# A change to a kernel

A Trainium2 kernel in Tile for eight cores. Each change is traced through the code before it is run; then its result is given, and at the end why.

## The inputs

From the reference program:

~~~python
kernel_name = 'mk_recurrent_d1_jaxref_r4_863e00'
~~~

The reference program's inputs, by name, type and shape, before any split over the cores:

~~~text
L0_attn_src: bfloat16 [4, 2048, 256]
L0_attn_Wq: bfloat16 [256, 1024]
L0_attn_bq: bfloat16 [1024]
L0_attn_Wk: bfloat16 [256, 1024]
L0_attn_bk: bfloat16 [1024]
L0_attn_Wv: bfloat16 [256, 1024]
L0_attn_bv: bfloat16 [1024]
L0_attn_Wo: bfloat16 [1024, 256]
L0_attn_bo: bfloat16 [256]
L0_attn_W1: bfloat16 [256, 1024]
L0_attn_b1: bfloat16 [1024]
L0_attn_W2: bfloat16 [1024, 256]
L0_attn_b2: bfloat16 [256]
L0_attn_g1: bfloat16 [256]
L0_attn_be1: bfloat16 [256]
L0_attn_g2: bfloat16 [256]
L0_attn_be2: bfloat16 [256]
L0_ffn_w_gate: bfloat16 [704, 256]
L0_ffn_w_up: bfloat16 [704, 256]
L0_ffn_w_down: bfloat16 [256, 704]
~~~

## The kernel

This version passes the check below.

~~~python
from contextlib import ExitStack
from concourse import bass, mybir
from concourse.masks import make_identity
F32 = mybir.dt.float32
BF16 = mybir.dt.bfloat16
F16 = mybir.dt.float16
ALU = mybir.AluOpType
ACTF = mybir.ActivationFunctionType
AX = mybir.AxisListType
NT = 8
D = 256
HD = 1024
FF = 1024
INNER = 704
NB = 44
GROUPS = [list(range(8))]
I16 = mybir.dt.int16
def input_shard_spec():
    return {
        "L0_attn_src": (("core_a", "core_b"), "hbm", None),
        "L0_ffn_w_gate": (("core_a", "core_b", "hbm"), None),
        "L0_ffn_w_up": (("core_a", "core_b", "hbm"), None),
        "L0_ffn_w_down": (("core_a", "core_b", "hbm"), None),
    }
def kernel(tc, ins, outs):
    nc = tc.nc
    V, A, P, T, S = nc.vector, nc.scalar, nc.gpsimd, nc.tensor, nc.sync
    src = ins["L0_attn_src"]
    out = outs[0]
    pid = V.partition_id()
    def row(name):
        return ins[name][:].rearrange("(o n) -> o n", o=1)
    with (
        tc.manual_schedule(),
        tc.sbuf_pool(name="const", bufs=1) as cp,
        tc.sbuf_pool(name="work", bufs=2) as wp,
        tc.psum_pool(name="pbig", bufs=2) as pb,
        ExitStack() as es,
    ):
        p1_cm = tc.sbuf_pool(name="p1", bufs=1)
        p1 = p1_cm.__enter__()
        x_sb = cp.tile([128, NT, D], BF16, name="x_sb")
        xv = src.rearrange("a (p t) d -> (a p) t d", p=128)
        S.dma_start(out=x_sb[:, 0:4, :], in_=xv[:, 0:4, :])
        bq1 = p1.tile([32, 2, 32], BF16, name="bq1")
        A.dma_start(out=bq1[:, 0, :], in_=ins["L0_attn_bk"][:].rearrange("(p n) -> p n", p=32))
        A.dma_start(out=bq1[:, 1, :], in_=ins["L0_attn_bq"][:].rearrange("(p n) -> p n", p=32))
        wk = p1.tile([128, 2, HD], BF16, name="wk")
        A.dma_start(out=wk[:], in_=ins["L0_attn_Wk"].rearrange("(k p) n -> p k n", p=128))
        rk = p1.tile([128, HD], BF16, name="rk", tag="rr", bufs=2)
        A.dma_start(out=rk[:], in_=ins["L0_attn_Wk"][255:256, :].to_broadcast([128, HD]))
        S.dma_start(out=x_sb[:, 4:8, :], in_=xv[:, 4:8, :])
        wgu = p1.tile([88, 2, D], BF16, name="wgu")
        S.dma_start(out=wgu[:, 0, :], in_=ins["L0_ffn_w_gate"][:, :])
        S.dma_start(out=wgu[:, 1, :], in_=ins["L0_ffn_w_up"][:, :])
        wd = p1.tile([32, INNER], BF16, name="wd")
        S.dma_start(out=wd[:], in_=ins["L0_ffn_w_down"][:, :])
        wq = p1.tile([128, 2, HD], BF16, name="wq")
        S.dma_start(out=wq[:], in_=ins["L0_attn_Wq"].rearrange("(k p) n -> p k n", p=128))
        rq = p1.tile([128, HD], BF16, name="rq", tag="rr", bufs=2)
        S.dma_start(out=rq[:], in_=ins["L0_attn_Wq"][255:256, :].to_broadcast([128, HD]))
        ident = cp.tile([128, 128], BF16, name="ident")
        make_identity(nc, ident[:])
        mhalf = cp.tile([128, 8], F32, name="mhalf")
        P.memset(mhalf[:], -0.5)
        mone = cp.tile([128, 1], F32, name="mone")
        P.memset(mone[:], -1.0)
        xb = p1.tile([128, NT, D], BF16, name="xb")
        P.memset(xb[:, :, 255:256], 1.0)
        pg_cm = tc.psum_pool(name="pg", bufs=1)
        pg = pg_cm.__enter__()
        zt = cp.tile([128, 512], BF16, name="zt")
        V.memset(zt[:], 0.0)
        def keep_warm(ps, n):
            for _ in range(n):
                T.matmul(ps, zt[:, 0:128], zt[:], start=True, stop=True)
        st6 = cp.tile([128, NT, 6], F32, name="st6")
        mv = cp.tile([128, NT, 2], F32, name="mv")
        rstd = cp.tile([128, NT], F32, name="rstd")
        nmr = cp.tile([128, NT], F32, name="nmr")
        ve = cp.tile([128, NT], F32, name="ve")
        x16 = cp.tile([128, NT, D], F16, name="x16")
        xT = p1.tile([128, 2, 1024], BF16, name="xT")
        def ln0_stats(t0, n):
            bs = slice(t0, t0 + n)
            for t in range(t0, t0 + n):
                V.bn_stats(out=st6[:, t, :], in_=x_sb[:, t, :])
            for t in range(t0, t0 + n):
                V.bn_aggr(out=mv[:, t, :], in_=st6[:, t, :])
            V.tensor_scalar(ve[:, bs], mv[:, bs, 1], 1e-5, None, ALU.add)
            P.tensor_tensor(rstd[:, bs], ve[:, bs], mhalf[:, 0:n], ALU.pow)
        def ln0_xb(t):
            V.tensor_scalar(xb[:, t, 0:255], x_sb[:, t, 0:255], mv[:, t, 0:1], rstd[:, t : t + 1], ALU.subtract, ALU.mult)
        def ln0_xT(t):
            tp = pg.tile([128, 2, 2, 128], BF16, name="tp", tag="pt", bufs=2)
            for i in range(2):
                for k in range(2):
                    T.transpose(tp[:, k, i, :], xb[:, t + i, k * 128 : (k + 1) * 128], ident[:])
            A.copy(xT[:, :, t * 128 : t * 128 + 256], tp[:].rearrange("p k t n -> p k (t n)"))
        def fold(eng, w, r, brow):
            eng.tensor_tensor(w[:, 0, :], w[:, 0, :], r[:], ALU.subtract)
            eng.tensor_tensor(w[0:127, 1, :], w[0:127, 1, :], r[0:127, :], ALU.subtract)
            S.dma_start(out=w[127:128, 1, :], in_=brow)
        kvbd = p1.tile([128, 8, 128], BF16, name="kvbd")
        ksbd = p1.tile([128, 8, 16], BF16, name="ksbd")
        hs1 = p1.tile([128, 16], BF16, name="hs1")
        hsel = p1.tile([128, 8, 128], BF16, name="hsel")
        tmask = p1.tile([128, NT], BF16, name="tmask")
        ones_r = cp.tile([1, 128], BF16, name="ones_r")
        g2h = cp.tile([128, D], BF16, name="g2h")
        be2h = cp.tile([128, D], BF16, name="be2h")
        hqs = [cp.tile([128, 768], BF16, name=f"hq{i}") for i in range(2)]
        onehot = p1.tile([128, 2], BF16, name="onehot")
        ident16 = cp.tile([128, 128], F16, name="ident16")
        def pool_consts():
            P.tensor_copy(ident16[:], ident[:])
            P.memset(onehot[:], 0.0)
            P.affine_select(out=onehot[:], in_=onehot[:], compare_op=ALU.not_equal, fill=1.0, base=-127, pattern=[[0, 2]], channel_multiplier=1)
            V.memset(kvbd[:], 0.0)
            V.memset(ksbd[:], 0.0)
            P.memset(hs1[:], 0.0)
            for q in range(8):
                P.affine_select(out=hs1[:], in_=hs1[:], compare_op=ALU.not_equal, fill=1.0, base=-16 * q, pattern=[[-1, 16]], channel_multiplier=1)
            P.tensor_copy(hsel[:].rearrange("p c (i d) -> p (c i) d", i=2), hs1[:].unsqueeze(2).to_broadcast([128, 16, 64]))
        def pool_consts2():
            P.memset(tmask[:], 1.0)
            P.affine_select(out=tmask[:], in_=tmask[:], compare_op=ALU.is_ge, fill=0.0, base=0, pattern=[[-16, NT]], channel_multiplier=1)
            P.affine_select(out=tmask[:], in_=tmask[:], compare_op=ALU.is_ge, fill=0.0, base=15, pattern=[[16, NT]], channel_multiplier=-1)
            P.memset(ones_r[:], 1.0)
            for h in hqs:
                P.memset(h[:, 704:768], 0.0)
        pool_consts()
        ln0_stats(0, 2)
        V.tensor_scalar(bq1[:], bq1[:], 1.0, None, ALU.add)
        warm = pg.tile([128, 512], F32, name="warm", tag="pt", bufs=2)
        keep_warm(warm[:], 11)
        ln0_stats(2, 2)
        ln0_xb(0)
        ln0_xb(1)
        ln0_xT(0)
        pool_consts2()
        fold(V, wk, rk, bq1[:, 0, :])
        ln0_xb(2)
        ln0_xb(3)
        ln0_xT(2)
        ln0_stats(4, 4)
        wv = p1.tile([128, 2, HD], BF16, name="wv")
        S.dma_start(out=wv[:], in_=ins["L0_attn_Wv"].rearrange("(k p) n -> p k n", p=128))
        rv = p1.tile([128, HD], BF16, name="rv", tag="rr", bufs=2)
        S.dma_start(out=rv[:], in_=ins["L0_attn_Wv"][255:256, :].to_broadcast([128, HD]))
        wo = p1.tile([128, 8, D], BF16, name="wo")
        S.dma_start(out=wo[:], in_=ins["L0_attn_Wo"].rearrange("(c p) n -> p c n", p=128))
        w1 = cp.tile([128, 2, FF], BF16, name="w1")
        S.dma_start(out=w1[:], in_=ins["L0_attn_W1"].rearrange("(k p) n -> p k n", p=128))
        w2 = cp.tile([128, 8, D], BF16, name="w2")
        S.dma_start(out=w2[:], in_=ins["L0_attn_W2"].rearrange("(c p) n -> p c n", p=128))
        def row_bcast(name):
            t = cp.tile([128, D], BF16, name="rb_" + name)
            S.dma_start(out=t[:], in_=row(name).to_broadcast([128, D]))
            return t
        g2_r = row_bcast("L0_attn_g2")
        be2_r = row_bcast("L0_attn_be2")
        bo_1 = cp.tile([1, D], BF16, name="bo_1")
        S.dma_start(out=bo_1[:], in_=row("L0_attn_bo"))
        b2_1 = cp.tile([1, D], BF16, name="b2_1")
        S.dma_start(out=b2_1[:], in_=row("L0_attn_b2"))
        cols = cp.tile([128, 12], BF16, name="cols")
        colf = cp.tile([128, 12], F32, name="colf")
        with nc.allow_non_contiguous_dma(reason="small vectors"):
            S.dma_start(out=cols[:, 0:2], in_=ins["L0_attn_g1"][:].rearrange("(k p) -> p k", p=128))
            S.dma_start(out=cols[:, 2:4], in_=ins["L0_attn_be1"][:].rearrange("(k p) -> p k", p=128))
            S.dma_start(out=cols[:, 4:12], in_=ins["L0_attn_b1"][:].rearrange("(k p) -> p k", p=128))
        GT = p1.tile([128, 2, HD], BF16, name="GT")
        g_ps = [None, None]
        qT = cp.tile([128, 8, 1024], BF16, name="qT")
        def elu1(dst, ps):
            e = wp.tile([128, 1024], BF16, name="e", tag="e")
            A.activation(e[:], ps, ACTF.Exp, bias=mone[:])
            V.scalar_tensor_tensor(dst, e[:], 1.0, ps, ALU.min, ALU.max)
        def k_mm(u):
            h, p = divmod(u, 4)
            kp = pb.tile([128, 2, 512], F32, name="kp", tag="big")
            for i in range(2):
                t = 2 * p + i
                for k in range(2):
                    T.matmul(kp[:, i, :], xT[:, k, t * 128 : (t + 1) * 128], wk[:, k, h * 512 : (h + 1) * 512], start=(k == 0), stop=(k == 1))
            return kp
        def k_elu(kp):
            kb = wp.tile([128, 2, 512], BF16, name="kb", tag="kb")
            elu1(kb[:].rearrange("p i n -> p (i n)"), kp[:].rearrange("p i n -> p (i n)"))
            return kb
        def k_g(u, kb):
            h, p = divmod(u, 4)
            if p == 0:
                g_ps[h] = pg.tile([128, 2, 512], F32, name="g", tag="g")
            for i in range(2):
                for m in range(2):
                    T.matmul(g_ps[h][:, m, :], xb[:, 2 * p + i, m * 128 : (m + 1) * 128], kb[:, i, :], start=(p == 0 and i == 0), stop=(p == 3 and i == 1))
        def g_out(h):
            if h == 0:
                A.copy(GT[:, :, 0:512], g_ps[0][:])
            else:
                A.copy(GT[:, 0, 512:1024], g_ps[1][:, 0, :])
                V.tensor_copy(GT[:, 1, 512:1024], g_ps[1][:, 1, :])
        def scale_of(am, sc, rs, src3):
            return [
                lambda: V.tensor_reduce(am, src3, AX.X, ALU.max, apply_absolute_value=True),
                lambda: V.tensor_scalar(sc, am, 1.0 / 6.0, 1e-12, ALU.mult, ALU.max),
                lambda: V.reciprocal(rs, sc),
            ]
        def round_c(sq, vf):
            A.copy(sq, vf)
        def round_c2(sq):
            return [
                lambda: V.tensor_scalar(sq.bitcast(I16), sq.bitcast(I16), 0x7F80, None, ALU.bitwise_and),
                lambda: V.tensor_scalar(sq, sq, 1.0, 96.0, ALU.max, ALU.mult),
            ]
        def run(*ls):
            ls = [list(l) for l in ls]
            while any(ls):
                for l in ls:
                    if l:
                        l.pop(0)()
        wguq = p1.tile([88, 2, 16, 16], F16, name="wguq")
        wdq = p1.tile([32, 16, NB], BF16, name="wdq")
        class WQ:
            def __init__(self, tag, parts, n, src3, perm):
                nblk = n // 16
                self.parts, self.n, self.nblk, self.src3, self.perm = parts, n, nblk, src3, perm
                self.am = p1.tile([parts, nblk], F32, name="wam" + tag)
                self.sc = p1.tile([parts, nblk], F32, name="wsc" + tag)
                self.rs = p1.tile([parts, nblk], F32, name="wrs" + tag)
                self.v = wp.tile([parts, n], F32, name="wv" + tag, tag="hv")
                self.sq = wp.tile([parts, n], BF16, name="wsq" + tag, tag="hsq")
                self.tb = wp.tile([parts, n], BF16, name="wtb" + tag, tag="htb")
            def s1(self):
                return scale_of(self.am[:], self.sc[:], self.rs[:], self.src3) + [
                    lambda: V.tensor_scalar(self.rs[:], self.rs[:], 1.0 - 2.0 ** -14, None, ALU.mult),
                    lambda: P.tensor_tensor(self.perm(self.v), self.src3, self.rs[:].unsqueeze(2).to_broadcast([self.parts, self.nblk, 16]), ALU.mult),
                ]
            def s2(self):
                return round_c2(self.sq[:]) + [lambda: P.tensor_tensor(self.tb[:], self.v[:], self.sq[:], ALU.add)]
            def s3(self):
                V.tensor_tensor(self.tb[:], self.tb[:], self.sq[:], ALU.subtract)
        qgu = WQ("gu", 88, 512, wgu[:].rearrange("p a (b j) -> p (a b) j", j=16), lambda v: v[:].rearrange("p (a j b) -> p a b j", a=2, j=16))
        qd = WQ("d", 32, INNER, wd[:].rearrange("p (b j) -> p b j", j=16), lambda v: v[:].rearrange("p (j b) -> p b j", j=16))
        wguT = p1.tile([128, 4, 88], F16, name="wguT")
        wdT = p1.tile([128, 6, 32], BF16, name="wdT")
        wguG = p1.tile([128, 8, 4, 88], F16, name="wguG")
        wdG = p1.tile([128, 8, 6, 32], BF16, name="wdG")
        kvx = p1.tile([128, 528], BF16, name="kvx")
        def w_s4():
            qgu.s3()
            qd.s3()
            for a in range(2):
                P.tensor_tensor(
                    wguq[:, a], qgu.tb[:].rearrange("p (a j b) -> p a j b", a=2, j=16)[:, a],
                    qgu.sc[:, a * 16 : a * 16 + 16].unsqueeze(1).to_broadcast([88, 16, 16]), ALU.mult)
            P.tensor_tensor(wdq[:], qd.tb[:].rearrange("p (j b) -> p j b", j=16), qd.sc[:].unsqueeze(1).to_broadcast([32, 16, NB]), ALU.mult)
            P.memset(wdT[:, 5, :], 0.0)
        def w_s5():
            tpw = pg.tile([128, 4, 128], F16, name="tpw", tag="pt", bufs=2)
            wguq_f = wguq[:].rearrange("p a j b -> p a (j b)")
            for a in range(2):
                for k in range(2):
                    T.transpose(tpw[:, a * 2 + k, 0:88], wguq_f[:, a, k * 128 : (k + 1) * 128], ident16[0:88, 0:88])
            A.copy(wguT[:], tpw[:, :, 0:88])
            tpd = pg.tile([128, 6, 32], BF16, name="tpd", tag="pt", bufs=2)
            wdq_f = wdq[:].rearrange("p j b -> p (j b)")
            for c in range(6):
                w = min(128, INNER - c * 128)
                T.transpose(tpd[:w, c, :], wdq_f[:, c * 128 : c * 128 + w], ident[0:32, 0:32])
            A.copy(wdT[:, 0:5, :], tpd[:, 0:5, :])
            A.copy(wdT[0:64, 5, :], tpd[0:64, 5, :])
            with tc.collective(replica_groups=GROUPS, shared_outs=[wguG[:], wdG[:]], sems=2) as cc:
                r0, r1 = cc.sems
                i0 = cc.remote_dma_broadcast_einops(
                    wguG[:].rearrange("p r a n -> p r (a n)"), wguT[:].rearrange("p a n -> p (a n)"),
                    remote_sem=r0, repeat="R p f -> S p R f")
                i1 = cc.remote_dma_broadcast_einops(
                    wdG[:].rearrange("p r c n -> p r (c n)"), wdT[:].rearrange("p c n -> p (c n)"),
                    remote_sem=r1, repeat="R p f -> S p R f")
                cc.wait_inc(r0, i0, acquire=[wguG[:]])
                cc.wait_inc(r1, i1, acquire=[wdG[:]])
        xqT = p1.tile([128, 2, 1024], F16, name="xqT")
        class XQ:
            def __init__(self, t0):
                self.t0 = t0
            def s1(self):
                t0 = self.t0
                self.xf = xf = wp.tile([128, 2, D], F32, name="xf", tag="xf")
                self.am = wp.tile([128, 32], F32, name="xam", tag="xam")
                self.sc = wp.tile([128, 32], F32, name="xsc", tag="xsc")
                self.rs = rs = wp.tile([128, 32], F32, name="xrs", tag="xrs")
                self.sch = wp.tile([128, 32], F16, name="xsch", tag="xsch", bufs=3)
                self.v = v = wp.tile([128, 2, 16, 16], F32, name="xv", tag="xv")
                for t in range(t0, t0 + 2):
                    A.activation(xf[:, t - t0, :], x_sb[:, t, :], ACTF.Identity, bias=nmr[:, t : t + 1], scale=rstd[:, t : t + 1])
                xs = xf[:].rearrange("p t (b j) -> p (t b) j", j=16)
                def mul(t):
                    P.tensor_tensor(
                        v[:, t].rearrange("p j b -> p b j"), xs[:, t * 16 : t * 16 + 16, :],
                        rs[:, t * 16 : t * 16 + 16].unsqueeze(2).to_broadcast([128, 16, 16]), ALU.mult)
                return scale_of(self.am[:], self.sc[:], rs[:], xs) + [
                    lambda: V.tensor_copy(self.sch[:], self.sc[:]), lambda: mul(0), lambda: mul(1),
                    lambda: P.tensor_copy(x16[:, t0 : t0 + 2, :], xf[:]),
                ]
            def s2(self):
                self.sq = wp.tile([128, 512], BF16, name="xsq", tag="xsq")
                self.tb = wp.tile([128, 512], BF16, name="xtb", tag="xtb")
                vf = self.v[:].rearrange("p t j b -> p (t j b)")
                round_c(self.sq[:], vf)
                return round_c2(self.sq[:]) + [lambda: P.tensor_tensor(self.tb[:], vf, self.sq[:], ALU.add)]
            def s3(self):
                tb = self.tb
                xq = wp.tile([128, 2, 256], F16, name="xq", tag="xq")
                def mul(t):
                    V.tensor_tensor(
                        xq[:, t, :].rearrange("p (j b) -> p j b", j=16), tb[:].rearrange("p (t j b) -> p t j b", t=2, j=16)[:, t],
                        self.sch[:, t * 16 : t * 16 + 16].unsqueeze(1).to_broadcast([128, 16, 16]), ALU.mult)
                def tr():
                    self.tp = tp = pm.tile([128, 2, 2, 128], F16, name="tp16", tag="m")
                    for t in range(2):
                        for k in range(2):
                            T.transpose(tp[:, k, t, :], xq[:, t, k * 128 : (k + 1) * 128], ident16[:])
                return [lambda: V.tensor_tensor(tb[:], tb[:], self.sq[:], ALU.subtract), lambda: mul(0), lambda: mul(1), tr]
            def s4(self):
                t0 = self.t0
                A.copy(xqT[:, :, t0 * 128 : t0 * 128 + 256], self.tp[:].rearrange("p k t n -> p k (t n)"))
        xqs = [XQ(2 * i) for i in range(4)]
        def wq_fold():
            fold(P, wq, rq, bq1[:, 1, :])
        def pool_late():
            P.tensor_copy(colf[:], cols[:])
            P.tensor_scalar(g2h[:], g2_r[:], 0.5, 0.0, ALU.mult, ALU.add)
            P.tensor_scalar(be2h[:], be2_r[:], 0.5, 0.0, ALU.mult, ALU.add)
        def wv_fold():
            fold(V, wv, rv, row("L0_attn_bv"))
        def xb_pair(t):
            ln0_xb(t)
            ln0_xb(t + 1)
            ln0_xT(t)
        def nmr_all():
            V.scalar_tensor_tensor(nmr[:], mv[:, :, 0], -1.0, rstd[:], ALU.mult, ALU.mult)
        def w_s2():
            for q in (qgu, qd):
                round_c(q.sq[:], q.v[:])
            run(qgu.s2(), qd.s2())
        def q_mm(c):
            qp = pb.tile([128, 1024], F32, name="qp", tag="big")
            for k in range(2):
                for th in range(2):
                    ts_ = slice(th * 512, th * 512 + 512)
                    T.matmul(qp[:, ts_], wq[:, k, c * 128 : (c + 1) * 128], xT[:, k, ts_], start=(k == 0), stop=(k == 1))
            return qp
        kvG = wp.tile([128, 8, 528], BF16, name="kvG", tag="h1")
        def kv_send():
            ks_ps = pm.tile([128, 8, 2], F32, name="ks", tag="m")
            for c in range(8):
                T.matmul(ks_ps[:, c, :], GT[:, 1, c * 128 : (c + 1) * 128], onehot[:], start=True, stop=True)
            kvp = [pm.tile([128, 4, 128], F32, name="kv", tag="m") for _ in range(2)]
            for c in range(8):
                cs = slice(c * 128, (c + 1) * 128)
                for k in range(2):
                    T.matmul(kvp[c // 4][:, c % 4, :], wv[:, k, cs], GT[:, k, cs], start=(k == 0), stop=(k == 1))
            V.tensor_copy(kvx[:, 512:528].bitcast(F32), ks_ps[:, :, 0])
            for i in range(2):
                dst = kvx[:, i * 256 : i * 256 + 256].rearrange("p (c d) -> p c d", c=4)
                V.tensor_copy(dst[0:64], kvp[i][0:64, :, 0:64])
                A.copy(dst[64:128], kvp[i][64:128, :, 64:128])
            with tc.collective(replica_groups=GROUPS, shared_outs=[kvG[:]], sems=1) as cc:
                (r0,) = cc.sems
                i0 = cc.remote_dma_broadcast_einops(kvG[:], kvx[:], remote_sem=r0, repeat="R p f -> S p R f")
                cc.wait_inc(r0, i0, acquire=[kvG[:]])
        base = nc.vector.snap((pid // 2) * 2)
        M = cp.tile([128, 8, D], BF16, name="M")
        def kv_recv():
            kva = p1.tile([128, 528], BF16, name="kva")
            kvb = p1.tile([128, 528], BF16, name="kvb")
            V.tensor_copy(kva[:], kvG[:, bass.ds(base, 1), :].rearrange("p o f -> p (o f)"))
            V.tensor_copy(kvb[:], kvG[:, bass.ds(base + 1, 1), :].rearrange("p o f -> p (o f)"))
            a3 = kva[:, 0:512].rearrange("p (c d) -> p c d", c=8)
            b3 = kvb[:, 0:512].rearrange("p (c d) -> p c d", c=8)
            ka = kva[:, 512:528].bitcast(F32)
            kb_ = kvb[:, 512:528].bitcast(F32)
            for hh in range(2):
                ps = slice(hh * 64, hh * 64 + 64)
                V.tensor_tensor(kvbd[ps, :, hh * 64 : hh * 64 + 64], a3[ps], b3[ps], ALU.add)
                kd = ksbd[:].rearrange("p c h -> p (c h)")[ps, hh : hh + 127 : 18]
                V.tensor_tensor(kd, ka[ps], kb_[ps], ALU.add)
        def m_mm():
            for c0 in range(0, 8, 2):
                m_ps = pm.tile([128, 2, D], F32, name="mps", tag="m")
                for c in range(2):
                    T.matmul(m_ps[:, c, :], kvbd[:, c0 + c, :], wo[:, c0 + c, :], start=True, stop=True)
                A.copy(M[:, c0 : c0 + 2, :], m_ps[:])
        extras = {
            0: [lambda: xb_pair(4), wq_fold], 1: [lambda: xb_pair(6), nmr_all, lambda: run(qgu.s1())], 2: [lambda: run(qd.s1())],
            3: [lambda: run(xqs[0].s1())], 4: [w_s2, lambda: g_out(0)], 5: [wv_fold, lambda: run(xqs[0].s2())],
            6: [w_s4, lambda: run(xqs[1].s1())], 7: [w_s5],
            8: [kv_send, lambda: run(xqs[1].s2(), xqs[0].s3(), xqs[2].s1())], 9: [xqs[0].s4],
            10: [lambda: run(xqs[2].s2(), xqs[1].s3(), xqs[3].s1()), pool_late], 11: [xqs[1].s4, kv_recv],
            12: [lambda: run(xqs[3].s2(), xqs[2].s3()), m_mm], 13: [xqs[2].s4], 14: [lambda: run(xqs[3].s3())], 15: [xqs[3].s4],
        }
        ups = {}
        def unit_mm(u):
            if u < 16:
                ups[u] = k_mm(u) if u < 8 else q_mm(u - 8)
        unit_mm(0)
        unit_mm(1)
        for u in range(16):
            if u < 8:
                kb = k_elu(ups[u])
                if u == 7:
                    unit_mm(9)
                    k_g(u, kb)
                    g_out(1)
                    w_s5()
                    pg_cm.__exit__(None, None, None)
                    pm = es.enter_context(tc.psum_pool(name="pm", bufs=4))
                    continue
                for f in extras[u]:
                    f()
                unit_mm(u + 2)
                k_g(u, kb)
            else:
                elu1(qT[:, u - 8, :], ups[u][:])
                unit_mm(u + 2)
                warm = pm.tile([128, 512], F32, name="warm", tag="m")
                keep_warm(warm[:], 2)
                for f in extras[u]:
                    f()
        gs = cp.tile([128, NT, D], BF16, name="gs")
        gb = cp.tile([128, NT, D], BF16, name="gb")
        class Tile:
            def __init__(self, t):
                self.t = t
            def gate(self):
                t = self.t
                self.gp = pb.tile([128, 2, 512], F32, name="gp", tag="big")
                self.up = pb.tile([128, 2, 512], F32, name="up", tag="big")
                for a, ps in ((0, self.gp), (1, self.up)):
                    for k in range(2):
                        for hh in range(2):
                            T.matmul(
                                ps[:, hh, 0:352].rearrange("p (r n) -> p r n", r=4), xqT[:, k, t * 128 : (t + 1) * 128],
                                wguG[:, hh * 4 : hh * 4 + 4, a * 2 + k, :], start=(k == 0), stop=(k == 1))
            def silu(self):
                self.sg = wp.tile([128, 2, 352], F32, name="sg", tag="sg")
                A.activation(self.sg[:], self.gp[:, :, 0:352], ACTF.Silu)
            def hscale(self):
                hf = wp.tile([128, 2, 352], F32, name="hf", tag="hf")
                am = wp.tile([128, NB], F32, name="ham", tag="ham")
                sc = wp.tile([128, NB], F32, name="hsc", tag="hsc")
                rs = wp.tile([128, NB], F32, name="hrs", tag="hrs")
                self.scb = wp.tile([128, NB], BF16, name="hscb", tag="hscb", bufs=3)
                self.v = wp.tile([128, 16, NB], F32, name="hv", tag="hv")
                V.tensor_tensor(hf[:], self.sg[:], self.up[:, :, 0:352], ALU.mult)
                h3 = hf[:].rearrange("p a (b j) -> p (a b) j", j=16)
                return scale_of(am[:], sc[:], rs[:], h3) + [
                    lambda: V.tensor_copy(self.scb[:], sc[:]),
                    lambda: P.tensor_tensor(self.v[:].rearrange("p j b -> p b j"), h3, rs[:].unsqueeze(2).to_broadcast([128, NB, 16]), ALU.mult),
                ]
            def cvt(self):
                self.sq = wp.tile([128, INNER], BF16, name="hsq", tag="hsq")
                round_c(self.sq[:], self.v[:].rearrange("p j b -> p (j b)"))
            def rnd(self):
                self.tb = wp.tile([128, INNER], BF16, name="htb", tag="htb")
                return round_c2(self.sq[:]) + [
                    lambda: P.tensor_tensor(self.tb[:], self.v[:].rearrange("p j b -> p (j b)"), self.sq[:], ALU.add)]
            def hq(self):
                tb = self.tb
                self.q = hqs[self.t % 2]
                return [lambda: V.tensor_tensor(tb[:], tb[:], self.sq[:], ALU.subtract), lambda: V.tensor_tensor(
                    self.q[:, 0:704].rearrange("p (j b) -> p j b", j=16), tb[:].rearrange("p (j b) -> p j b", j=16),
                    self.scb[:].unsqueeze(1).to_broadcast([128, 16, NB]), ALU.mult)]
            def tr(self):
                self.tp = pm.tile([128, 6, 128], BF16, name="tph", tag="m")
                for c in range(6):
                    T.transpose(self.tp[:, c, :], self.q[:, c * 128 : c * 128 + 128], ident[:])
            def hTc(self):
                self.hT = wp.tile([128, 6, 128], BF16, name="hT", tag="hT")
                A.copy(self.hT[:], self.tp[:])
            def down(self):
                self.fp = pm.tile([128, D], F32, name="fp", tag="m")
                for c in range(6):
                    T.matmul(self.fp[:].rearrange("p (r n) -> p r n", r=8), self.hT[:, c, :], wdG[:, :, c, :], start=(c == 0), stop=(c == 5))
            def tanh(self):
                self.th = wp.tile([128, D], F32, name="th", tag="th")
                A.activation(self.th[:], self.fp[:], ACTF.Tanh, scale=0.5)
            def gg(self):
                t = self.t
                g = wp.tile([128, D], BF16, name="gg", tag="gg", bufs=3)
                V.scalar_tensor_tensor(g[:], self.th[:], 1.0, self.fp[:], ALU.add, ALU.mult)
                V.tensor_tensor(gs[:, t, :], g[:], g2h[:], ALU.mult)
                P.tensor_tensor(gb[:, t, :], g[:], be2h[:], ALU.mult)
                P.tensor_tensor(gb[:, t, :], gb[:, t, :], x_sb[:, t, :], ALU.add)
        tiles = [Tile(t) for t in range(NT)]
        zT = p1.tile([128, NT, 128], BF16, name="zT")
        zTf = zT[:].rearrange("p t n -> p (t n)")
        def z_den():
            den = pm.tile([128, NT, 16], F32, name="den", tag="m")
            for t in range(NT):
                for c in range(8):
                    T.matmul(den[:, t, :], qT[:, c, t * 128 : (t + 1) * 128], ksbd[:, c, :], start=(c == 0), stop=(c == 7))
            zf = p1.tile([128, 128], F32, name="zf")
            zb = p1.tile([128, 128], BF16, name="zb")
            V.tensor_scalar(zf[:], den[:].rearrange("p t h -> p (t h)"), 1e-6, None, ALU.add)
            V.reciprocal(zf[:], zf[:])
            V.tensor_copy(zb[:], zf[:])
            ztp = pm.tile([128, 128], BF16, name="ztp", tag="m")
            T.transpose(ztp[:], zb[:], ident[:])
            V.tensor_tensor(zT[:], ztp[:].unsqueeze(1).to_broadcast([128, NT, 128]), tmask[:].unsqueeze(2).to_broadcast([128, NT, 128]), ALU.mult)
        def z_chunk(c):
            zs = wp.tile([128, 1024], BF16, name="zs", tag="e")
            for th in range(2):
                ts_ = slice(th * 512, th * 512 + 512)
                zp = pm.tile([128, 512], F32, name="zp", tag="m")
                T.matmul(zp[:], hsel[:, c, :], zTf[:, ts_], start=True, stop=True)
                A.copy(zs[:, ts_], zp[:])
            V.tensor_tensor(qT[:, c, :], qT[:, c, :], zs[:], ALU.mult)
        x1Ts = [cp.tile([128, 2, 512], BF16, name=f"x1T{i}") for i in range(2)]
        def ln_stats(ps, n, tag):
            s6 = wp.tile([128, n, 6], F32, name="s6", tag="s6" + tag)
            m2 = wp.tile([128, n, 2], F32, name="m2", tag="m2" + tag)
            rs2 = wp.tile([128, n], F32, name="rs2", tag="rs2" + tag)
            for i in range(n):
                V.bn_stats(out=s6[:, i, :], in_=ps[i])
                V.bn_aggr(out=m2[:, i, :], in_=s6[:, i, :])
            V.tensor_scalar(rs2[:], m2[:, :, 1], 1e-5, None, ALU.add)
            P.tensor_tensor(rs2[:], rs2[:], mhalf[:, 0:n], ALU.pow)
            return m2, rs2
        class Pair:
            def __init__(self, t0):
                self.t0 = t0
            def mm(self):
                self.ao = pm.tile([128, 2, D], F32, name="ao", tag="m")
                for i in range(2):
                    tt = self.t0 + i
                    ao = self.ao[:, i, :]
                    T.matmul(ao, ident16[:], x16[:, tt, :], start=True, stop=False)
                    T.matmul(ao, ones_r[:], bo_1[:], start=False, stop=False)
                    for c in range(8):
                        T.matmul(ao, qT[:, c, tt * 128 : (tt + 1) * 128], M[:, c, :], start=False, stop=(c == 7))
            def stats(self):
                self.m2, self.rs2 = ln_stats([self.ao[:, i, :] for i in range(2)], 2, "a")
            def norm(self):
                self.xh = []
                for i in range(2):
                    xh = wp.tile([128, D], BF16, name="xh", tag="xh", bufs=4)
                    V.tensor_scalar(xh[:], self.ao[:, i, :], self.m2[:, i, 0:1], self.rs2[:, i : i + 1], ALU.subtract, ALU.mult)
                    self.xh.append(xh)
            def tr(self):
                self.tp = pm.tile([128, 2, 2, 128], BF16, name="tpx", tag="m")
                for i in range(2):
                    for k in range(2):
                        T.transpose(self.tp[:, k, i, :], self.xh[i][:, k * 128 : (k + 1) * 128], ident[:])
            def evac(self):
                t0 = self.t0
                o = (t0 % 4) * 128
                for k in range(2):
                    A.activation(
                        x1Ts[t0 // 4][:, k, o : o + 256], self.tp[:, k].rearrange("p i n -> p (i n)"), ACTF.Identity,
                        bias=colf[:, 2 + k : 3 + k], scale=colf[:, k : k + 1])
        pairs = [Pair(2 * i) for i in range(4)]
        ZCH = {1: [0, 1, 2], 2: [3, 4, 5], 3: [6, 7]}
        h1s = {}
        def hp_mm(g, c):
            if c == 0:
                h1s[g] = wp.tile([128, 8, 512], BF16, name="h1", tag="h1")
            hp = pm.tile([128, 512], F32, name="hp", tag="m")
            for k in range(2):
                T.matmul(hp[:], w1[:, k, c * 128 : (c + 1) * 128], x1Ts[g][:, k, :], start=(k == 0), stop=(k == 1))
            A.activation(h1s[g][:, c, :], hp[:], ACTF.Gelu, bias=colf[:, 4 + c : 5 + c])
        def y_mm(yp, tt):
            g = tt // 4
            tk = slice((tt % 4) * 128, (tt % 4 + 1) * 128)
            T.matmul(yp, ones_r[:], b2_1[:], start=True, stop=False)
            for k in range(2):
                T.matmul(yp[:, k * 128 : (k + 1) * 128], x1Ts[g][:, k, tk], ident[:], start=False, stop=False)
            for c in range(8):
                T.matmul(yp, h1s[g][:, c, tk], w2[:, c, :], start=False, stop=(c == 7))
        def hps(g, c0):
            return [lambda c=c: hp_mm(g, c) for c in range(c0, c0 + 4)]
        FFN = {8: hps(0, 0), 9: hps(0, 4), 10: hps(1, 0), 11: hps(1, 4)}
        def at(l, i):
            return l[i] if 0 <= i < len(l) else None
        for s in range(12):
            t0, t1, t2, t3, t4 = (at(tiles, s - i) for i in range(5))
            p, p2 = at(pairs, s - 4), at(pairs, s - 5)
            if t4:
                t4.tanh()
            if t3:
                t3.hTc()
            if t0:
                t0.gate()
                t0.silu()
            if t1:
                t1.cvt()
            if t4:
                t4.gg()
            if t3:
                t3.down()
            if p:
                p.mm()
            if p2:
                p2.norm()
                p2.tr()
                p2.evac()
            run(t2.hq() if t2 else [], t0.hscale() if t0 else [], t1.rnd() if t1 else [])
            if s == 0:
                z_den()
            for c in ZCH.get(s, []):
                z_chunk(c)
            if t2:
                t2.tr()
            if p:
                p.stats()
            for f in FFN.get(s, []):
                f()
        p1_cm.__exit__(None, None, None)
        p3 = es.enter_context(tc.sbuf_pool(name="p3", bufs=1))
        ov = out.rearrange("a (h p t) d -> p (a h) t d", h=2, p=128)
        evs = [p3.tile([128, 8, 2, D], BF16, name=f"ev{i}") for i in range(4)]
        with tc.collective(replica_groups=GROUPS, shared_outs=[e[:] for e in evs], sems=4) as cc:
            def finish_pair(i, yp):
                m2, rs2 = ln_stats([yp[:, j, :] for j in range(2)], 2, "y")
                mine = wp.tile([128, 2, D], BF16, name="mine", tag="mine")
                for j in range(2):
                    tt = 2 * i + j
                    rr = wp.tile([128, D], BF16, name="rr2", tag="rr2")
                    V.tensor_scalar(rr[:], yp[:, j, :], m2[:, j, 0:1], rs2[:, j : j + 1], ALU.subtract, ALU.mult)
                    V.tensor_tensor(rr[:], rr[:], gs[:, tt, :], ALU.mult)
                    V.tensor_tensor(mine[:, j, :], rr[:], gb[:, tt, :], ALU.add)
                i0 = cc.remote_dma_broadcast_einops(
                    evs[i][:].rearrange("p r t d -> p r (t d)"), mine[:].rearrange("p t d -> p (t d)"),
                    remote_sem=cc.sems[i], repeat="R p f -> S p R f")
                cc.wait_inc(cc.sems[i], i0, acquire=[evs[i][:]])
                S.dma_start(out=ov[:, :, 2 * i : 2 * i + 2, :], in_=evs[i][:])
            for t in range(8):
                if t % 2 == 0:
                    yp = pb.tile([128, 2, D], F32, name="yp", tag="big")
                y_mm(yp[:, t % 2, :], t)
                if t % 2 == 1:
                    finish_pair(t // 2, yp)
~~~

## The check

Each version is built for the chip and then run in the instruction-level simulator with its race detector on. The run must end, and the outputs must be finite and agree with the reference within bounds. A version can fail by a data race, a semaphore race, a deadlock, NaN or inf, wrong values, a read of memory that it has not written, or a refusal by the build. The simulator fills memory that was never written with NaN and refuses most reads of bytes that still belong to an earlier tile. Tile gives a tile its slot at its first write; tiles of one tag take their slots in the order in which the code first writes them, while other ready work may be reordered; a deadlock over slots is found when the kernel is built.

## Change 1, to the kernel above

~~~diff
--- before.py
+++ after.py
@@ -46,9 +46,11 @@
         A.dma_start(out=bq1[:, 0, :], in_=ins["L0_attn_bk"][:].rearrange("(p n) -> p n", p=32))
         A.dma_start(out=bq1[:, 1, :], in_=ins["L0_attn_bq"][:].rearrange("(p n) -> p n", p=32))
         wk = p1.tile([128, 2, HD], BF16, name="wk")
-        A.dma_start(out=wk[:], in_=ins["L0_attn_Wk"].rearrange("(k p) n -> p k n", p=128))
         rk = p1.tile([128, HD], BF16, name="rk", tag="rr", bufs=2)
-        A.dma_start(out=rk[:], in_=ins["L0_attn_Wk"][255:256, :].to_broadcast([128, HD]))
+        for h in range(2):
+            hs = slice(h * 512, h * 512 + 512)
+            A.dma_start(out=wk[:, :, hs], in_=ins["L0_attn_Wk"].rearrange("(k p) n -> p k n", p=128)[:, :, hs])
+            A.dma_start(out=rk[:, hs], in_=ins["L0_attn_Wk"][255:256, hs].to_broadcast([128, 512]))
         S.dma_start(out=x_sb[:, 4:8, :], in_=xv[:, 4:8, :])
         wgu = p1.tile([88, 2, D], BF16, name="wgu")
         S.dma_start(out=wgu[:, 0, :], in_=ins["L0_ffn_w_gate"][:, :])
@@ -97,10 +99,10 @@
                 for k in range(2):
                     T.transpose(tp[:, k, i, :], xb[:, t + i, k * 128 : (k + 1) * 128], ident[:])
             A.copy(xT[:, :, t * 128 : t * 128 + 256], tp[:].rearrange("p k t n -> p k (t n)"))
-        def fold(eng, w, r, brow):
-            eng.tensor_tensor(w[:, 0, :], w[:, 0, :], r[:], ALU.subtract)
-            eng.tensor_tensor(w[0:127, 1, :], w[0:127, 1, :], r[0:127, :], ALU.subtract)
-            S.dma_start(out=w[127:128, 1, :], in_=brow)
+        def fold(eng, w, r, brow, hs=slice(0, HD)):
+            eng.tensor_tensor(w[:, 0, hs], w[:, 0, hs], r[:, hs], ALU.subtract)
+            eng.tensor_tensor(w[0:127, 1, hs], w[0:127, 1, hs], r[0:127, hs], ALU.subtract)
+            S.dma_start(out=w[127:128, 1, hs], in_=brow)
         kvbd = p1.tile([128, 8, 128], BF16, name="kvbd")
         ksbd = p1.tile([128, 8, 16], BF16, name="ksbd")
         hs1 = p1.tile([128, 16], BF16, name="hs1")
@@ -139,10 +141,11 @@
         ln0_xb(1)
         ln0_xT(0)
         pool_consts2()
-        fold(V, wk, rk, bq1[:, 0, :])
+        fold(V, wk, rk, bq1[0:16, 0, :], slice(0, 512))
         ln0_xb(2)
         ln0_xb(3)
         ln0_xT(2)
+        fold(V, wk, rk, bq1[16:32, 0, :], slice(512, HD))
         ln0_stats(4, 4)
         wv = p1.tile([128, 2, HD], BF16, name="wv")
         S.dma_start(out=wv[:], in_=ins["L0_attn_Wv"].rearrange("(k p) n -> p k n", p=128))
@@ -173,10 +176,12 @@
         GT = p1.tile([128, 2, HD], BF16, name="GT")
         g_ps = [None, None]
         qT = cp.tile([128, 8, 1024], BF16, name="qT")
-        def elu1(dst, ps):
-            e = wp.tile([128, 1024], BF16, name="e", tag="e")
-            A.activation(e[:], ps, ACTF.Exp, bias=mone[:])
-            V.scalar_tensor_tensor(dst, e[:], 1.0, ps, ALU.min, ALU.max)
+        es_ = {}
+        def exp1(u, ps):
+            es_[u] = wp.tile([128, 1024], BF16, name="e", tag="e")
+            A.activation(es_[u][:], ps, ACTF.Exp, bias=mone[:])
+        def elu1(u, dst, ps):
+            V.scalar_tensor_tensor(dst, es_.pop(u)[:], 1.0, ps, ALU.min, ALU.max)
         def k_mm(u):
             h, p = divmod(u, 4)
             kp = pb.tile([128, 2, 512], F32, name="kp", tag="big")
@@ -185,10 +190,6 @@
                 for k in range(2):
                     T.matmul(kp[:, i, :], xT[:, k, t * 128 : (t + 1) * 128], wk[:, k, h * 512 : (h + 1) * 512], start=(k == 0), stop=(k == 1))
             return kp
-        def k_elu(kp):
-            kb = wp.tile([128, 2, 512], BF16, name="kb", tag="kb")
-            elu1(kb[:].rearrange("p i n -> p (i n)"), kp[:].rearrange("p i n -> p (i n)"))
-            return kb
         def k_g(u, kb):
             h, p = divmod(u, 4)
             if p == 0:
@@ -354,7 +355,8 @@
                     T.matmul(qp[:, ts_], wq[:, k, c * 128 : (c + 1) * 128], xT[:, k, ts_], start=(k == 0), stop=(k == 1))
             return qp
         kvG = wp.tile([128, 8, 528], BF16, name="kvG", tag="h1")
-        def kv_send():
+        kvt = []
+        def kv_mm():
             ks_ps = pm.tile([128, 8, 2], F32, name="ks", tag="m")
             for c in range(8):
                 T.matmul(ks_ps[:, c, :], GT[:, 1, c * 128 : (c + 1) * 128], onehot[:], start=True, stop=True)
@@ -363,6 +365,9 @@
                 cs = slice(c * 128, (c + 1) * 128)
                 for k in range(2):
                     T.matmul(kvp[c // 4][:, c % 4, :], wv[:, k, cs], GT[:, k, cs], start=(k == 0), stop=(k == 1))
+            kvt.extend([ks_ps, kvp])
+        def kv_send():
+            ks_ps, kvp = kvt
             V.tensor_copy(kvx[:, 512:528].bitcast(F32), ks_ps[:, :, 0])
             for i in range(2):
                 dst = kvx[:, i * 256 : i * 256 + 256].rearrange("p (c d) -> p c d", c=4)
@@ -394,42 +399,48 @@
                 for c in range(2):
                     T.matmul(m_ps[:, c, :], kvbd[:, c0 + c, :], wo[:, c0 + c, :], start=True, stop=True)
                 A.copy(M[:, c0 : c0 + 2, :], m_ps[:])
+        pm = None
+        def swap_psum():
+            nonlocal pm
+            pg_cm.__exit__(None, None, None)
+            pm = es.enter_context(tc.psum_pool(name="pm", bufs=4))
         extras = {
             0: [lambda: xb_pair(4), wq_fold], 1: [lambda: xb_pair(6), nmr_all, lambda: run(qgu.s1())], 2: [lambda: run(qd.s1())],
-            3: [lambda: run(xqs[0].s1())], 4: [w_s2, lambda: g_out(0)], 5: [wv_fold, lambda: run(xqs[0].s2())],
-            6: [w_s4, lambda: run(xqs[1].s1())], 7: [w_s5],
-            8: [kv_send, lambda: run(xqs[1].s2(), xqs[0].s3(), xqs[2].s1())], 9: [xqs[0].s4],
-            10: [lambda: run(xqs[2].s2(), xqs[1].s3(), xqs[3].s1()), pool_late], 11: [xqs[1].s4, kv_recv],
-            12: [lambda: run(xqs[3].s2(), xqs[2].s3()), m_mm], 13: [xqs[2].s4], 14: [lambda: run(xqs[3].s3())], 15: [xqs[3].s4],
+            3: [lambda: run(xqs[0].s1())], 4: [lambda: g_out(0), w_s2], 5: [wv_fold, lambda: run(xqs[0].s2())],
+            6: [w_s4, lambda: run(xqs[1].s1())], 7: [],
+            8: [lambda: g_out(1), w_s5, swap_psum, kv_mm], 9: [lambda: run(xqs[1].s2(), xqs[0].s3()), kv_send],
+            10: [xqs[0].s4], 11: [lambda: run(xqs[1].s3()), pool_late],
+            12: [xqs[1].s4, lambda: run(xqs[2].s1())], 13: [kv_recv], 14: [lambda: run(xqs[2].s2())], 15: [],
         }
         ups = {}
         def unit_mm(u):
             if u < 16:
                 ups[u] = k_mm(u) if u < 8 else q_mm(u - 8)
+        def unit_ps(u):
+            return ups[u][:].rearrange("p i n -> p (i n)") if u < 8 else ups[u][:]
         unit_mm(0)
         unit_mm(1)
+        exp1(0, unit_ps(0))
         for u in range(16):
+            if u < 15:
+                exp1(u + 1, unit_ps(u + 1))
             if u < 8:
-                kb = k_elu(ups[u])
+                kb = wp.tile([128, 2, 512], BF16, name="kb", tag="kb")
+                elu1(u, kb[:].rearrange("p i n -> p (i n)"), unit_ps(u))
                 if u == 7:
-                    unit_mm(9)
                     k_g(u, kb)
-                    g_out(1)
-                    w_s5()
-                    pg_cm.__exit__(None, None, None)
-                    pm = es.enter_context(tc.psum_pool(name="pm", bufs=4))
-                    continue
-                for f in extras[u]:
-                    f()
+                    unit_mm(u + 2)
+                else:
+                    unit_mm(u + 2)
+                    k_g(u, kb)
+            else:
+                elu1(u, qT[:, u - 8, :], unit_ps(u))
                 unit_mm(u + 2)
-                k_g(u, kb)
-            else:
-                elu1(qT[:, u - 8, :], ups[u][:])
-                unit_mm(u + 2)
-                warm = pm.tile([128, 512], F32, name="warm", tag="m")
-                keep_warm(warm[:], 2)
-                for f in extras[u]:
-                    f()
+                if u > 8:
+                    warm = pm.tile([128, 512], F32, name="warm", tag="m")
+                    keep_warm(warm[:], 2)
+            for f in extras[u]:
+                f()
         gs = cp.tile([128, NT, D], BF16, name="gs")
         gb = cp.tile([128, NT, D], BF16, name="gb")
         class Tile:
@@ -582,6 +593,10 @@
                 T.matmul(yp, h1s[g][:, c, tk], w2[:, c, :], start=False, stop=(c == 7))
         def hps(g, c0):
             return [lambda c=c: hp_mm(g, c) for c in range(c0, c0 + 4)]
+        LATE = {
+            0: [lambda: run(xqs[2].s3()), lambda: run(xqs[3].s1())], 1: [xqs[2].s4, lambda: run(xqs[3].s2()), m_mm],
+            2: [lambda: run(xqs[3].s3())], 3: [xqs[3].s4],
+        }
         FFN = {8: hps(0, 0), 9: hps(0, 4), 10: hps(1, 0), 11: hps(1, 4)}
         def at(l, i):
             return l[i] if 0 <= i < len(l) else None
@@ -608,6 +623,8 @@
                 p2.tr()
                 p2.evac()
             run(t2.hq() if t2 else [], t0.hscale() if t0 else [], t1.rnd() if t1 else [])
+            for f in LATE.get(s, []):
+                f()
             if s == 0:
                 z_den()
             for c in ZCH.get(s, []):
~~~

### Trace

1. Hunks in order, no judgement.
 - Wk load: `wk` and `rk` arrive as two column halves of 512, four DMAs on the ACT queue.
 - `fold` gains `hs`; the Wk fold becomes two calls with bias rows `bq1[0:16, 0, :]` and `bq1[16:32, 0, :]`, the second after `ln0_xT(2)`.
 - `elu1` splits into `exp1` (tag "e", 2 slots) and `elu1`; `k_elu` goes.
 - `kv_send` splits into `kv_mm` (pm tiles `ks`, two `kv`) and `kv_send`, linked by `kvt`.
 - `extras` is rearranged; `swap_psum` closes `pg` and opens `pm`.
 - The unit loop issues `exp1(u + 1, ...)` first and runs `extras[u]` last.
 - `LATE` adds xqs[2], xqs[3] and `m_mm` work to steps 0 to 3.

2. Wk halves. `rearrange("(k p) n -> p k n", p=128)[:, :, hs]` gives [128, 2, 512], matching `wk[:, :, hs]`. The source `[255:256, hs]` broadcast is [128, 512], matching `rk[:, hs]`. Both halves together cover 1024 columns. This closes.

3. Fold halves. Is the bias row the right length? `bq1[0:16, 0, :]` is 16 × 32 = 512 elements, going into `w[127:128, 1, 0:512]`; rows 16 to 31 hold elements 512 to 1023, since the load used `(p n) -> p n` with p=32. Partition 127 is excluded from the subtraction by `w[0:127, 1, hs]`. The other callers keep `slice(0, HD)`. Both calls precede `unit_mm(0)`. This closes.

4. Exp ahead by one. Before the loop: `unit_mm(0)`, `unit_mm(1)`, `exp1(0)`. At u=0: `exp1(1)` takes the second "e" slot and `elu1(0)` ends the first e tile and kp 0; `unit_mm(2)` then takes the freed "big" slot. At u=1, `exp1(2)` reads ups[2] and takes e slot 0, whose reader was `elu1(0)`. At u=7, `exp1(8)` reads ups[8], made at u=6. At u=14, `exp1(15)` reads ups[15], made at u=13; at u=15 the guard `if u < 15` stops it. Two live e tiles and two live big tiles never need a third, so the slots close.

5. The new place of `extras`. What does `unit_mm(2)` at u=0 read? `k_mm(2)` has h=0, p=2, so t = 4 and 5, and the operand `xT[:, k, t * 128 : (t + 1) * 128]` covers columns 512 to 767. The writers of xT are the copies in `ln0_xT(t)`, each covering 256 columns from t × 128. Before the loop the code calls only `ln0_xT(0)` and `ln0_xT(2)`, which cover columns 0 to 511.

6. Who writes columns 512 to 767? Only `xb_pair(4)`, through its `ln0_xT(t)`, and it is still in `extras[0]`. In the old loop `for f in extras[u]: f()` stood before `unit_mm(u + 2)`. The new body for u=0 is `exp1(1)`, `elu1(0)`, `unit_mm(2)`, `k_g(0)`, and only then the extras. `xb_pair(4)` therefore comes after the matmul in code order.

7. Could the framework turn the order round? Dependencies are tracked in the order in which the code makes the accesses, so the later `A.copy` into those columns is a write after the read and must wait for the matmul. On TensorE the transposes of `xb_pair(4)` also sit behind `unit_mm(2)`. The suspicion holds: four matmuls of `k_mm(2)` load unwritten xT bytes as stationary operand. The tile itself has its slot from the earlier partial writes, so the fault is in its columns, not in the allocation. The filled value is NaN.

8. The same at u=1: `unit_mm(3)` reads t = 6 and 7, columns 768 to 1023, while `xb_pair(6)` is in `extras[1]`, run after it. At u=2 `k_g(2)` reads `xb` for t = 4, 5, written by then.

9. Tag "g" has one slot. At u=4 `k_g(4)` first writes the second g tile, while `g_out(0)`, the last reader of the first, is now in `extras[4]`, after it. Does that close a circle? The `A.copy` of g_ps[0] needs only `k_g(3)`, and on ScalarE it stands after `exp1(5)`, which needs `unit_mm(5)` from u=3. None of these wait for `k_g(4)`. TensorE stalls until the copy runs, and the copy is ready work on another engine. No cycle is visible; how strictly `tc.manual_schedule()` orders allocation across engines is not printed.

10. The pm pool, 4 slots. `kv_mm` at u=8 takes three (`ks`, `kv`, `kv`), the warm tile at u=9 the fourth. The `tp16` of `xqs[0].s3` then needs a freed slot, and the warm tile, which nothing reads, frees its own once its two matmuls are done, ahead of the `tp16` transposes on TensorE. Those matmuls do not need `tp16`, so again there is no circle.

11. `pm` as a name: `pm = None` in the kernel body, then `nonlocal pm` in `swap_psum`. `kv_mm` runs after it in `extras[8]`, and u=8 skips the warm tile through `if u > 8`. `w_s5` uses `pg` before the exit. This closes.

12. `LATE`. Gate reads xqT for tile t at step s = t. `xqs[2].s4` (tiles 4, 5) runs at s=1 and `xqs[3].s4` (tiles 6, 7) at s=3, both before s=4. `m_mm` at s=1 comes before the first `p.mm()` at s=4, and `kv_recv` at u=13 fills kvbd and ksbd before `z_den` at s=0. These close.

13. Weighing. The read in step 7 happens on every schedule, since code order makes it a read before the only write. It comes at the second unit after the prologue, long before any output. The slot handovers in steps 9 and 10 are the other risk, a build deadlock if allocation were strictly in code order, but the printed lines show no cycle. The forecast is a failure by a read of never-written xT columns 512 to 767 in `k_mm(2)`.

Verdict before the run: it reads memory that it has not written, or goes out of bounds (chance of passing: 3 in 100).

### Result

The version read memory that it had not written, or went out of bounds.

~~~text
concourse.bass_interp.WorkerFailure: Worker process crashed during simulation: 1 (exit code 1), 2 (exit code 1), 3 (exit code 1), 4 (exit code 1), 5 (exit code 1), 6 (exit code 1), 7 (exit code 1), 8 (exit code 1)
Worker 1 raised RuntimeError: Attempt to read data for sbuf tensor xT_153 (id: 25) accessed memory that's uninitialized
(The other workers' errors are in this exception's `raised`, and on stderr.)
~~~

## Trying a fix

Steps 6 to 8 found this fault: the message's `xT_153` is `xT`, read by `k_mm(2)` ahead of `xb_pair(4)`; `k_mm(3)` is the same slip with `xb_pair(6)`. Both pairs must precede `unit_mm(u + 2)`; only they move, so the other extras keep their late place.

~~~diff
--- before.py
+++ after.py
@@ -406,5 +406,5 @@
             pm = es.enter_context(tc.psum_pool(name="pm", bufs=4))
         extras = {
-            0: [lambda: xb_pair(4), wq_fold], 1: [lambda: xb_pair(6), nmr_all, lambda: run(qgu.s1())], 2: [lambda: run(qd.s1())],
+            0: [wq_fold], 1: [nmr_all, lambda: run(qgu.s1())], 2: [lambda: run(qd.s1())],
             3: [lambda: run(xqs[0].s1())], 4: [lambda: g_out(0), w_s2], 5: [wv_fold, lambda: run(xqs[0].s2())],
             6: [w_s4, lambda: run(xqs[1].s1())], 7: [],
@@ -428,4 +428,6 @@
                 kb = wp.tile([128, 2, 512], BF16, name="kb", tag="kb")
                 elu1(u, kb[:].rearrange("p i n -> p (i n)"), unit_ps(u))
+                if u < 2:
+                    xb_pair(4 + 2 * u)
                 if u == 7:
                     k_g(u, kb)
~~~

At u=0 columns 512 to 767 of `xT`, at u=1 columns 768 to 1023, are now written before the matmuls that read them. No tile is added. The build had already accepted the late handovers of `g` and of the `pm` slots, which stay as they were. The remaining risk is a fault in the split `kv_mm`/`kv_send` or in `LATE` that the early stop hid; their producers, recounted, all precede their readers. Chance of passing: 88 in 100.

The patched version passed the check.

The pass confirms the cause: with both `xb_pair` calls ahead of `unit_mm(u + 2)` no unwritten read is left, though the patched version was not run on a chip. It cures the fault and adds only the order that the reads need. It gives up the late place of these two calls, while `wq_fold`, `nmr_all` and `qgu.s1` stay late. By the code, directly before `elu1(u, ...)`, after `exp1(u + 1, ...)`, would also serve.

## Why change 1 failed

Tile takes its dependencies from the accesses in code order, so a read that stands before the only write of its bytes gets no wait for it. Before the change `for f in extras[u]: f()` stood ahead of `unit_mm(u + 2)` and protected these columns. The rule is from the code and the run. A chip would be harmed: the first 512 key columns of tiles 4 to 7 would come from stale SBUF (not run).

The trace in hindsight. Steps 5 to 7 decided it, on the right cause; step 8 found the second pair. Step 13 is false in "the second unit after the prologue": the prologue issues units 0 and 1, so `k_mm(2)` is the first unit after it. The forecast does not rest on that. Steps 9 and 10 left slot deadlock open, partly on the unprinted ordering of `tc.manual_schedule()`; the failing version had already been built and reached the simulator, and the patched version keeps `g_out(0)` in `extras[4]` and the same `kv_mm`, `kv_send` order, so the build accepts both.

To carry over. When a loop body is reordered so that deferred work runs after the prefetching matmul, list for each deferred call which bytes it writes and check that the prefetch does not read them first.
